# A change to a kernel

A Trainium2 kernel in raw Bass. Each change is traced through the code before it is run; then its result is given, and at the end why.

## The inputs

From the reference program:

~~~python
kernel_name = 'mk_conv_preact_d4_conv_nchw64_r2_539ff7'
~~~

The reference program's inputs, by name, type and shape:

~~~text
x: float32 [8, 32, 128, 128]
L0_conv_sigma: float32 []
L1_conv_proj_weight: float32 [32, 288]
L1_conv_proj_bias: float32 [32]
L1_conv_bn_gamma: float32 [32]
L1_conv_bn_beta: float32 [32]
L1_conv_scale_w: float32 [32, 32]
L1_conv_scale_b: float32 [32]
L2_conv_w_off: float32 [18, 32, 3, 3]
L2_conv_b_off: float32 [18]
L2_conv_gn_off_g: float32 [18]
L2_conv_gn_off_b: float32 [18]
L2_conv_w_dsc: float32 [32, 32, 9, 1]
L2_conv_b_dsc: float32 [32]
L2_conv_gn_g: float32 [32]
L2_conv_gn_b: float32 [32]
L3_conv_weight: float32 [32, 32, 3, 3]
L3_conv_bias: float32 [32]
L3_conv_offset_w: float32 [18, 32, 3, 3]
L3_conv_offset_b: float32 [18]
L3_conv_mod_w: float32 [9, 32, 3, 3]
L3_conv_mod_b: float32 [9]
~~~

## The kernel

This version passes the check below. Parts that the changes do not touch are left out, as marked.

~~~python
from contextlib import ExitStack
import concourse.bass as bass
from concourse import mybir
F32 = mybir.dt.float32
I32 = mybir.dt.int32
U32 = mybir.dt.uint32
ALU = mybir.AluOpType
ACT = mybir.ActivationFunctionType
AX = mybir.AxisListType
B, C, H, W = 8, 32, 128, 128
P = 128
GI = P // C
NG = B // GI
PX = H * W
BANK = 512
GN_EPS = 1e-5
class Space:
# ... lines 18 to 21 left out
    def sb(self, name, shape, dt=F32):
        return self.ctx.enter_context(self.nc.sbuf_tensor(f"{self.tag}_{name}", shape, dt))
    def ps(self, name, shape=(P, BANK), dt=F32):
        return self.ctx.enter_context(self.nc.psum_tensor(f"{self.tag}_{name}", list(shape), dt))
    def sem(self, name):
        self.sems.append(self.nc.alloc_semaphore(f"{self.tag}_{name}"))
        return self.sems[-1]
# ... lines 29 to 41 left out
SNAKE_TAPS = (0, 8, 1, 7, 2, 6, 3, 5)
# ... lines 43 to 50 left out
OFFS = GI * 18 + GI
def blur(nc, x, sigma, x1):
    NB = 16
    CH = B * C // NB
    COLS = NB * W
    Q = COLS // BANK
# ... lines 57 to 60 left out
    with ExitStack() as ctx:
# ... lines 62 to 69 left out
        half = s.sb("half", [P, Q, BANK])
# ... lines 71 to 73 left out
        term = s.sb("term", [P, P])
        sg = s.sb("sigma", [P, 1])
# ... lines 76 to 107 left out
        def _(sp):
            sp.dma_start(sg[:, :], bass.AP(tensor=sigma.tensor, offset=0, ap=[[0, P], [1, 1]])).then_inc(sigma_in, 16)
# ... lines 110 to 118 left out
        def _(pool):
# ... lines 120 to 123 left out
            def norm(t, slot, first):
                pool.wait_ge(rstd_ready, t + 1)
                pool.tensor_tensor(cen[slot][:, :, :], cen[slot][:, :, :], rstd[:, :].unsqueeze(2).to_broadcast((P, NB, W)),
                                   ALU.mult).then_inc(normed, 1)
            in_pairs(pool, CH, norm)
        @block.scalar
        def _(act):
            act.wait_ge(exp_in, 1)
            act.activation(g[:, :], ax2[:, :], ACT.Exp, scale=-0.5).then_inc(exp_done, 1)
            def store(t, slot):
                act.wait_ge(x1_ready, t + 1)
                act.dma_start(x1_v[:, bass.ds(t * NB, NB), :], xs[slot][:, :, :]).then_inc(stored[slot], 16)
            def chunk(t, slot, first):
# ... lines 137 to 143 left out
                act.activation(std[:, :], p_stat[:, 1, 0:NB], ACT.Sqrt, bias=eps[:, :]).then_inc(std_ready, 1)
                for q in range(Q):
# ... lines 146 to 148 left out
                    act.activation(half[:, q, :], p_half[q % 2][:, :], ACT.Copy).then_inc(half_copied, 1)
# ... lines 150 to 152 left out
        def _(dve):
# ... lines 154 to 167 left out
            dve.tensor_tensor(ax2[:, :], ax[:, :], ax[:, :], ALU.mult).then_inc(exp_in, 1)
# ... lines 169 to 186 left out
            def chunk(t, slot, first):
# ... lines 188 to 190 left out
                dve.tensor_reduce(rowsum[:, :], xs[slot][:, :, :], AX.X, ALU.add).then_inc(rowsum_ready, 1)
# ... lines 192 to 194 left out
                dve.tensor_tensor(cen[slot][:, :, :], xs[slot][:, :, :],
                                  p_stat[:, 0, 0:NB].unsqueeze(2).to_broadcast((P, NB, W)), ALU.subtract).then_inc(centred, 1)
                dve.wait_ge(squared, t + 1)
                dve.tensor_reduce(sqsum[:, :], squares[:, :, :], AX.X, ALU.add).then_inc(sqsum_ready, 1)
# ... lines 199 to 236 left out
class Kept:
    VECTORS = ['L1_conv_proj_bias', 'L1_conv_bn_gamma', 'L1_conv_bn_beta', 'L1_conv_scale_b', 'L2_conv_b_off',
               'L2_conv_gn_off_g', 'L2_conv_gn_off_b', 'L2_conv_b_dsc', 'L2_conv_gn_g', 'L2_conv_gn_b', 'L3_conv_bias']
    N_PAR = len(VECTORS) + 1
# ... lines 241 to 252 left out
        self.w_dsc = s.sb("w_dsc", [P, 9, P])
# ... lines 254 to 267 left out
def make_weights(nc, a, k):
# ... lines 269 to 271 left out
    with ExitStack() as ctx:
# ... lines 273 to 275 left out
        rows = s.sb("rows", [k.N_PAR, GI, 32])
# ... lines 277 to 287 left out
        def _(pool):
            pool.memset(rows[:, :, :], 0.0).then_inc(cleared, 1)
# ... lines 290 to 292 left out
        def _(sp):
            sp.dma_start(k.const[:, :], a["const"]).then_inc(const_in, 16)
            sp.wait_ge(cleared, 1)
            for i, name in enumerate(k.VECTORS + ['L3_conv_offset_b']):
                n = a[name].shape[0]
                sp.dma_start(rows[i:i + 1, :, 0:n], bass.AP(tensor=a[name].tensor, offset=0, ap=[[0, 1], [0, GI], [1, n]])).then_inc(rows_in, 16)
            sp.dma_start(rows[k.N_PAR - 1:k.N_PAR, :, 18:27],
                         bass.AP(tensor=a['L3_conv_mod_b'].tensor, offset=0, ap=[[0, 1], [0, GI], [1, 9]])).then_inc(rows_in, 16)
# ... lines 301 to 307 left out
        def _(dve):
# ... lines 309 to 313 left out
            dve.wait_ge(nat_in, 16 * GI * sum(len(j[1]) for j in jobs))
# ... lines 315 to 320 left out
        def _(pe):
            pe.wait_ge(const_in, 16)
            pe.wait_ge(rows_in, 16 * (k.N_PAR + 1))
            pe.transpose(tr[0][:, 0:k.N_PAR], rows[:, :, :].rearrange("v b o -> v (b o)"), k.ident[0:k.N_PAR, 0:k.N_PAR]).then_inc(turned, 1)
            pe.wait_ge(blocks, 2)
            for i, (n, t0, nt) in enumerate(turns, 1):
# ... lines 327 to 332 left out
        def _(act):
            act.wait_ge(turned, 1)
            act.activation(k.par[:, :], tr[0][:, 0:k.N_PAR], ACT.Copy).then_inc(copied, 1)
            for i, (n, t0, nt) in enumerate(turns, 1):
                act.wait_ge(turned, i + 1)
                act.activation(jobs[n][0][:, t0:t0 + nt, :].rearrange("p t o -> p (t o)"), tr[i % 4][:, 0:nt * P],
                               ACT.Copy).then_inc(copied, 1)
PAD = 4
HP = H + 2 * PAD
def gate_conv(nc, k, x1, g):
# ... lines 343 to 345 left out
    UR = BANK // W
    NU = H // UR
    with ExitStack() as ctx:
        s = Space(nc, ctx, f"gateconv{g}")
        xg = s.sb("x", [P, H, W])
        xn = s.sb("xn", [P, H + 2, W + 2])
# ... lines 352 to 354 left out
        hid = [s.sb(f"hid{i}", [P, BANK]) for i in range(2)]
# ... lines 356 to 373 left out
        def _(dve):
# ... lines 375 to 387 left out
            dve.scalar_tensor_tensor(k.norm1[:, g, 1:2], mv[:, 0:1], -1.0, k.norm1[:, g, 0:1], ALU.mult, ALU.mult).then_inc(coef_ready, 1)
            dve.wait_ge(normed, 1)
            dve.tensor_copy(xn[:, 1:H + 1, 0:1], xn[:, 1:H + 1, W:W + 1])
            link(dve.tensor_copy(xn[:, 1:H + 1, W + 1:W + 2], xn[:, 1:H + 1, 1:2]))
            dve.tensor_copy(xn[:, 0, :], xn[:, H, :])
            dve.tensor_copy(xn[:, H + 1, :], xn[:, 1, :]).then_inc(padded, 1)
            def stats(u, slot, first):
                dve.wait_ge(hid_ready, u + 1)
                dve.bn_stats(hst[:, bass.ds(u, 1), :].rearrange("p u s -> p (u s)"), hid[slot][:, :]).then_inc(hid_used, 1)
# ... lines 397 to 400 left out
        def _(act):
            act.wait_ge(var_ready, 1)
            act.activation(std[:, :], mv[:, 1:2], ACT.Sqrt, bias=k.eps[:, :]).then_inc(std_ready, 1)
            act.wait_ge(coef_ready, 1)
            act.activation(xn[:, 1:H + 1, 1:W + 1], xg[:, :, :], ACT.Identity, bias=k.norm1[:, g, 1:2],
                           scale=k.norm1[:, g, 0:1]).then_inc(normed, 1)
            def silu(u, slot, first):
# ... lines 408 to 410 left out
                act.activation(hid[slot][:, :], acc[slot][:, :], ACT.Silu, bias=k.vec('L1_conv_proj_bias')).then_inc(hid_ready, 1)
            in_pairs(act, NU, silu)
        @block.tensor
        def _(pe):
            pe.wait_ge(padded, 1)
            def conv(u, slot, first):
                if not first:
                    pe.wait_ge(hid_ready, u - 1)
                for t in range(9):
                    dy, dx = divmod(t, 3)
                    ins = pe.matmul(acc[slot][:, :], k.w_gate[:, t, :], xn[:, bass.ds(u * UR + dy, UR), dx:dx + W],
# ... lines 422 to 424 left out
def gate_scale(nc, k):
    with ExitStack() as ctx:
# ... lines 427 to 454 left out
        def _(act):
            act.wait_ge(var_in, 1)
            act.activation(std[:, :], mu[:, :], ACT.Sqrt, bias=k.eps[:, :], scale=1.0 / NG).then_inc(std_ready, 1)
            act.wait_ge(logits_ready, 1)
            act.activation(sig[:, :], p_log[:, 0:NG], ACT.Sigmoid, bias=k.vec('L1_conv_scale_b')).then_inc(sig_ready, 1)
        @block.vector
        def _(dve):
# ... lines 462 to 467 left out
            link(dve.tensor_reduce(mu[:, :], p_mean[:, 0:NG], AX.X, ALU.add))
            link(dve.tensor_scalar(mu[:, :], mu[:, :], 1.0 / NG, None, ALU.mult))
            link(dve.tensor_scalar(d[:, :], k.hidden[:, :, 0], mu[:, :], None, ALU.subtract))
            link(dve.tensor_tensor(e[:, :], d[:, :], d[:, :], ALU.mult))
            dve.tensor_tensor(e[:, :], e[:, :], k.hidden[:, :, 1], ALU.add).then_inc(spread_in, 1)
            dve.wait_ge(spread_ready, 1)
            dve.tensor_reduce(mu[:, :], p_var[:, 0:NG], AX.X, ALU.add).then_inc(var_in, 1)
            dve.wait_ge(std_ready, 1)
            link(dve.reciprocal(std[:, :], std[:, :]))
            link(dve.tensor_tensor(std[:, :], std[:, :], k.vec('L1_conv_bn_gamma'), ALU.mult))
            dve.tensor_scalar(pooled[:, :], d[:, :], std[:, :], k.vec('L1_conv_bn_beta'), ALU.mult, ALU.add).then_inc(pooled_ready, 1)
            dve.wait_ge(sig_ready, 1)
            link(dve.tensor_scalar(sig[:, :], sig[:, :], 0.1, None, ALU.add))
            dve.tensor_tensor(k.gate[:, :, :], k.norm1[:, :, :], sig[:, :].unsqueeze(2).to_broadcast((P, NG, 2)), ALU.mult)
def residual(nc, k, base, inner, func, scale, bias, result, xn, g):
    base_v, result_v = (t.rearrange("(g b) c h w -> g (b c) h w", g=NG)[g] for t in (base, result))
    UR = 8
    NU = H // UR
    HALF = UR // 2
    with ExitStack() as ctx:
# ... lines 488 to 505 left out
        def _(sp):
            for u in range(NU):
                if inner is not None:
# ... lines 509 to 513 left out
        def _(pool):
            for r in (PAD - 1, PAD + H):
                pool.memset(xn[:, r, PAD - 1:PAD + W + 1], 0.0)
            for c in (PAD - 1, PAD + W):
                pool.memset(xn[:, PAD:PAD + H, c:c + 1], 0.0)
# ... lines 519 to 523 left out
        def _(act):
            for u in range(NU):
                if inner is not None:
# ... lines 527 to 533 left out
                act.activation(act_out[u % 2][:, :, :], src, func, bias=bias, scale=scale).then_inc(act_ready, 1)
            act.wait_ge(var_ready, 1)
            act.activation(std[:, :], mv[:, 1:2], ACT.Sqrt, bias=k.eps[:, :]).then_inc(std_ready, 1)
            act.wait_ge(coef_ready, 1)
            act.activation(xn[:, PAD:PAD + H, PAD:PAD + W], xg[:, :, :], ACT.Identity, bias=coef[:, 1:2], scale=coef[:, 0:1])
        @block.vector
        def _(dve):
# ... lines 541 to 544 left out
                dve.wait_ge(chain, n[0])
            for u in range(NU):
                dve.wait_ge(loaded[u], 16)
                dve.wait_ge(act_ready, u + 1)
                v = xg[:, u * UR:(u + 1) * UR, :]
                dve.tensor_tensor(v, v, act_out[u % 2][:, :, :], ALU.add).then_inc(sum_ready, 1)
                dve.wait_ge(sum_ready, u + 1)
                for i in range(2):
                    ins = dve.bn_stats(st[:, 2 * u + i, :], xg[:, u * UR + i * HALF:u * UR + (i + 1) * HALF, :].rearrange("p h w -> p (h w)"))
            link(ins)
            dve.bn_aggr(mv[:, :], st[:, :, :].rearrange("p u s -> p (u s)")).then_inc(var_ready, 1)
# ... lines 556 to 561 stand in the diff
    TR = 8
    NT = H // TR
    with ExitStack() as ctx:
        s = Space(nc, ctx, f"snakeoff{g}")
        raw = s.sb("raw", [P, H, W])
        tanh = [s.sb(f"tanh{i}", [P, TR, W]) for i in range(2)]
        st = s.sb("stats", [P, NU, 6])
        mv = s.sb("mean_var", [P, 2])
        gm = s.sb("group_mean", [P, 1])
        d = s.sb("d", [P, 1])
        e = s.sb("e", [P, 1])
# ... lines 573 to 577 left out
        p_off = [s.ps(f"off{i}", [P, TR, 32]) for i in range(2)]
# ... lines 579 to 593 left out
        def _(pe):
            def conv(u, slot, first):
                if not first:
                    pe.wait_ge(raw_ready, u - 1)
                for t in range(9):
                    dy, dx = divmod(t, 3)
                    ins = pe.matmul(acc[slot][:, :], k.w_off2[:, t, :],
                                    xn[:, bass.ds(u * UR + (PAD - 1 + dy), UR), PAD - 1 + dx:PAD - 1 + dx + W],
# ... lines 602 to 617 left out
        def _(act):
            def evacuate(u, slot, first):
                act.wait_ge(conv_done, u + 1)
                act.activation(raw[:, bass.ds(u * UR, UR), :].rearrange("p h w -> p (h w)"), acc[slot][:, :], ACT.Identity,
                               bias=k.vec('L2_conv_b_off')).then_inc(raw_ready, 1)
            in_pairs(act, NU, evacuate)
            act.wait_ge(var_ready, 1)
            act.activation(std[:, :], p_var[:, 0:1], ACT.Sqrt, bias=k.eps[:, :]).then_inc(std_ready, 1)
            act.wait_ge(coef_ready, 1)
            def squash(t, slot, first):
                if not first:
                    act.wait_ge(sums_ready, t - 1)
                act.activation(tanh[slot][:, :, :], raw[:, bass.ds(t * TR, TR), :], ACT.Tanh, bias=coef[:, 1:2],
                               scale=coef[:, 0:1]).then_inc(tanh_ready, 1)
            in_pairs(act, NT, squash)
        @block.vector
        def _(dve):
# ... lines 635 to 639 left out
            def stats(u, slot, first):
                dve.wait_ge(raw_ready, u + 1)
                dve.bn_stats(st[:, bass.ds(u, 1), :].rearrange("p u s -> p (u s)"),
                             raw[:, bass.ds(u * UR, UR), :].rearrange("p h w -> p (h w)")).then_inc(stats_done, 1)
# ... lines 644 to 650 left out
            link(dve.tensor_tensor(d[:, :], d[:, :], d[:, :], ALU.mult))
            dve.tensor_tensor(e[:, :], d[:, :], mv[:, 1:2], ALU.add).then_inc(var_in, 1)
            dve.wait_ge(std_ready, 1)
            link(dve.reciprocal(std[:, :], std[:, :]))
            link(dve.tensor_tensor(coef[:, 0:1], std[:, :], k.vec('L2_conv_gn_off_g'), ALU.mult))
            link(dve.tensor_tensor(d[:, :], gm[:, :], coef[:, 0:1], ALU.mult))
            dve.tensor_tensor(coef[:, 1:2], k.vec('L2_conv_gn_off_b'), d[:, :], ALU.subtract).then_inc(coef_ready, 1)
            def keep(t, slot, first):
                dve.wait_ge(sums_ready, t + 1)
                dve.tensor_copy(off[:, bass.ds(t * TR, TR), :], p_off[slot][:, :, :]).then_inc(off_ready, 1)
            in_pairs(dve, NT, keep)
def snake(nc, k, xn, off, pre, g):
    UR = 8
    NU = H // UR
    COLS = UR * W
    REACH = [abs(t - 4) for t in SNAKE_TAPS]
# ... lines 667 to 684 stand in the diff
        diff = s.sb("diff", [P, DR, HP])
        dk = [s.sb(f"dk{i}", [P, DR, P]) for i in range(2)]
# ... lines 687 to 692 stand in the diff
        mv = s.sb("mean_var", [P, 2])
        gm = s.sb("group_mean", [P, 1])
        d = s.sb("d", [P, 1])
        e = s.sb("e", [P, 1])
        std = s.sb("std", [P, 1])
        p_d = [s.ps(f"d{i}") for i in range(2)]
        p_t = [s.ps(f"t{i}", [P, COLS]) for i in range(2)]
        p_o = s.ps("o", [P, COLS])
# ... lines 701 to 707 stand in the diff
        v_used = s.sem("v_used")
        p_ready = s.sem("p_ready")
        p_used = s.sem("p_used")
        t_ready = s.sem("t_ready")
        t_copied = s.sem("t_copied")
        w_done = s.sem("w_done")
        out_ready = s.sem("out_ready")
        out_copied = s.sem("out_copied")
        ob_stats = s.sem("ob_stats")
        stored = s.sem("stored")
        mean_in = s.sem("mean_in")
# ... lines 719 to 723 left out
        def units(eng, body):
            body(0, True, False)
            with eng.Fori(1, NU - 1) as u:
# ... lines 727 to 729 left out
        def _(sp):
            def store(u, first, last):
                sp.wait_ge(out_copied, u + 1)
                sp.dma_start(pre[:, bass.ds(u * UR, UR), :].rearrange("p h w -> p (h w)"), ob[:, :]).then_inc(stored, 16)
# ... lines 734 to 736 left out
        def _(pe):
            def turn_d(u, q, first):
                tap, n = SNAKE_TAPS[q], REACH[q]
                if q == 0:
                    pe.wait_ge(diff_ready, u + 1)
                for i, (r0, nr) in enumerate(GROUPS[q]):
                    G = first_g[q] + i
                    if not (first and G < 2):
                        pe.wait_ge(dk_copied, u * NG_ + (G - 1))
                    for r in range(nr):
                        ins = pe.transpose(p_d[G % 2][:, r * P:(r + 1) * P], diff[:, 4 - n + r0 + r, tap:tap + W], k.ident)
                    ins.then_inc(turned, 1)
# ... lines 749 to 776 stand in the diff
                    ins = pe.matmul(p_o[:, half * BANK:(half + 1) * BANK], k.w_dsc[:, SNAKE_TAPS[q], :],
                                    tk[q % 2][:, half * BANK:(half + 1) * BANK], start=False, stop=(q == NS - 1))
                ins.then_inc(w_done, 1)
            pe.wait_ge(padded, 1)
            turn_d(0, 0, True)
            def unit(u, first, last):
                for q in range(NS):
                    if q < NS - 1:
                        turn_d(u, q + 1, first)
                    elif not last:
                        turn_d(u + 1, 0, False)
                    add_products(u, q, first)
# ... lines 789 to 795 stand in the diff
            weigh(NU - 1, NS - 1)
            pe.wait_ge(mean_in, 1)
            pe.matmul(p_d[0][:, 0:1], k.quad_mean, mv[:, 0:1], start=True, stop=True).then_inc(mean_ready, 1)
            pe.wait_ge(var_in, 1)
            pe.matmul(p_d[1][:, 0:1], k.quad_mean, e[:, :], start=True, stop=True).then_inc(var_ready, 1)
        @block.scalar
        def _(act):
            def copy_d(u, q, first):
                if not (first and q < 2):
                    if q >= 2:
                        v, p = u * NV + first_v[q - 1], u * NP_ + first_p[q - 1]
                    else:
                        v, p = (u - 1) * NV + (first_v + [NV])[q + NS - 1], (u - 1) * NP_ + (first_p + [NP_])[q + NS - 1]
                    act.wait_ge(v_ready, v)
                    act.wait_ge(p_ready, p)
                for i, (r0, nr) in enumerate(GROUPS[q]):
                    G = first_g[q] + i
# ... lines 813 to 831 stand in the diff
                    if q < NS - 1:
# ... lines 833 to 839 stand in the diff
                        else:
                            copy_out_loop(u)
            def copy_out_loop(u):
                act.wait_ge(w_done, u * NS)
                act.wait_ge(stored, (u - 1) * 16)
                act.wait_ge(ob_stats, u - 1)
                act.activation(ob[:, :], p_o[:, :], ACT.Identity, bias=k.vec('L2_conv_b_dsc')).then_inc(out_copied, 1)
            units(act, unit)
# ... lines 848 to 875 stand in the diff
            n = [0]
            def link(ins):
                n[0] += 1
                ins.then_inc(chain, 1)
                dve.wait_ge(chain, n[0])
            dve.tensor_copy(xn[:, 0:PAD, PAD:PAD + W], xn[:, PAD:PAD + 1, PAD:PAD + W].to_broadcast((P, PAD, W)))
            link(dve.tensor_copy(xn[:, PAD + H:HP, PAD:PAD + W], xn[:, PAD + H - 1:PAD + H, PAD:PAD + W].to_broadcast((P, PAD, W))))
            dve.tensor_copy(xn[:, :, 0:PAD], xn[:, :, PAD:PAD + 1].to_broadcast((P, HP, PAD)))
            dve.tensor_copy(xn[:, :, PAD + W:HP], xn[:, :, PAD + W - 1:PAD + W].to_broadcast((P, HP, PAD))).then_inc(padded, 1)
            dve.wait_ge(padded, 1)
            def differences(u):
# ... lines 887 to 906 stand in the diff
                clips(u, slot)
                dve.wait_ge(clip_ready, u + 1)
                for q in range(NS):
                    if q == NS - 1 and not last:
                        dve.wait_ge(turned, u * NG_ + NG_)
# ... lines 912 to 924 stand in the diff
                unit(i * 2, 0, False)
# ... lines 926 to 931 stand in the diff
            dve.wait_ge(mean_in, 1)
            dve.wait_ge(mean_ready, 1)
            link(dve.tensor_copy(gm[:, :], p_d[0][:, 0:1]))
            link(dve.tensor_tensor(d[:, :], mv[:, 0:1], gm[:, :], ALU.subtract))
            link(dve.tensor_tensor(d[:, :], d[:, :], d[:, :], ALU.mult))
            dve.tensor_tensor(e[:, :], d[:, :], mv[:, 1:2], ALU.add).then_inc(var_in, 1)
            dve.wait_ge(std_ready, 1)
            link(dve.reciprocal(std[:, :], std[:, :]))
            link(dve.tensor_tensor(k.snake_gn[:, 0:1], std[:, :], k.vec('L2_conv_gn_g'), ALU.mult))
            link(dve.tensor_tensor(d[:, :], gm[:, :], k.snake_gn[:, 0:1], ALU.mult))
            dve.tensor_tensor(k.snake_gn[:, 1:2], k.vec('L2_conv_gn_b'), d[:, :], ALU.subtract)
def dcn_offsets(nc, k, xn, offs, g):
    UR = 8
    NU = H // UR
    K2 = 9
    with ExitStack() as ctx:
# ... lines 948 to 956 left out
        p_t = [s.ps(f"t{i}", [P, UR, GI, 32]) for i in range(2)]
# ... lines 958 to 969 left out
        def _(pe):
            def turn_back(u, slot, first):
# ... lines 972 to 974 left out
                for r in range(UR):
                    ins = pe.transpose(p_t[slot][:, r, :, :].rearrange("p b o -> p (b o)"), cm[slot][:, r, :], k.ident)
                ins.then_inc(turned, 1)
            def conv(u, slot, first):
                if not first:
                    pe.wait_ge(cm_ready, u - 1)
                for half in range(2):
                    for t in range(9):
                        dy, dx = divmod(t, 3)
                        ins = pe.matmul(acc[slot][:, half * BANK:(half + 1) * BANK], k.w_off3[:, t, :],
                                        xn[:, bass.ds(u * UR + (4 * half + PAD - 1 + dy), 4), PAD - 1 + dx:PAD - 1 + dx + W],
# ... lines 986 to 1003 left out
        def _(act):
            def bias(u, slot, first):
# ... lines 1006 to 1008 left out
                act.activation(cm[slot][:, :, :].rearrange("p h w -> p (h w)"), acc[slot][:, :], ACT.Identity, bias=k.bias3).then_inc(cm_ready, 1)
            def sigmoid(u, slot, first):
# ... lines 1011 to 1013 left out
                act.activation(sig[slot][:, :, :, :], p_t[slot][:, :, :, 18:27], ACT.Sigmoid).then_inc(sig_ready, 1)
            bias(0, 0, True)
            bias(1, 1, True)
            sigmoid(0, 0, True)
            bias(2, 0, False)
            sigmoid(1, 1, True)
            bias(3, 1, False)
            with act.Fori(2, NU // 2) as i:
                sigmoid(i * 2 - 2, 0, False)
                bias(i * 2, 0, False)
                sigmoid(i * 2 - 1, 1, False)
                bias(i * 2 + 1, 1, False)
# ... lines 1026 to 1028 left out
        def _(dve):
            def unit(u, slot, first):
                dve.wait_ge(sig_ready, u + 1)
                o = p_t[slot][:, :, :, 0:18]
                dve.tensor_reduce(msum[slot][:, :, :], sig[slot][:, :, :, :], AX.X, ALU.add).then_inc(msum_ready, 1)
                dve.tensor_reduce(far[:, bass.ds(u, 1)], o, AX.XYZ, ALU.max, apply_absolute_value=True)
# ... lines 1035 to 1038 left out
                dve.tensor_scalar(keep[slot][:, :, GI * 18:OFFS], msum[slot][:, :, :], 1.0 / K2, None, ALU.mult).then_inc(keep_ready, 1)
# ... lines 1040 to 1047 left out
        def _(sp):
            def store(u, slot, first):
                sp.wait_ge(keep_ready, u + 1)
                sp.dma_start(offs[bass.ds(u * UR, UR), :, :].rearrange("h w f -> w h f"), keep[slot][:, :, :]).then_inc(stored[slot], 16)
# ... lines 1052 to 1054 left out
def dcn_gather(nc, k, xn, offs, table, x3, out, g):
    x3_v, out_v = (t.rearrange("(g b) c h w -> g (b c) h w", g=NG)[g] for t in (x3, out))
    table_v = table.rearrange("(b h w) c -> b w h c", b=GI, h=H)
    UR = 4
    NU = H // UR
    with ExitStack() as ctx:
# ... lines 1061 to 1069 left out
        def rows(eng, n, body):
            body(0, True)
            with eng.Fori(1, n) as u:
                body(u, False)
        @block.scalar
        def _(act):
            def stage(u, first):
                if not first:
                    act.wait_ge(turned, u)
                act.activation(win[:, :, :], xn[:, bass.ds(u * UR + PAD, UR), PAD:PAD + W], ACT.Copy).then_inc(win_ready, 1)
            rows(act, NU, stage)
        @block.tensor
        def _(pe):
# ... lines 1083 to 1089 left out
            rows(pe, NU, turn_rows)
        @block.vector
        def _(dve):
# ... lines 1093 to 1097 left out
            rows(dve, NU, copy)
        @block.sync
        def _(sp):
            def store(u, first):
                sp.wait_ge(tb_ready, u + 1)
                for b in range(GI):
                    sp.dma_start(table_v[b, :, bass.ds(u * UR, UR), :], tb[:, :, b * C:(b + 1) * C]).then_inc(stored, 16)
            rows(sp, NU, store)
# ... lines 1106 to 1108 left out
def gather_rows(nc, k, offs, table, x3_v, out_v, tag, h0, n_rows):
    K2 = 9
    with ExitStack() as ctx:
        s = Space(nc, ctx, f"gather{tag}")
        off = s.sb("off", [P, OFFS])
# ... lines 1114 to 1129 left out
        near = [s.sb(f"near{i}", [P, 4, GI, C]) for i in range(3)]
        prod = s.sb("prod", [P, 4, GI, C])
        half = s.sb("half", [P, 2, P])
        samp = [s.sb(f"samp{i}", [P, P]) for i in range(2)]
        tk = [s.sb(f"tk{i}", [P, P]) for i in range(2)]
        p_t = [s.ps(f"t{i}") for i in range(2)]
        p_o = s.ps("o")
# ... lines 1137 to 1146 left out
        w_done = s.sem("w_done")
# ... lines 1148 to 1153 left out
        def rows(eng, body):
            body(0, True)
            with eng.Fori(1, n_rows) as h:
                body(h, False)
        @block.sync
        def _(sp):
            def load(h, first):
                if not first:
                    sp.wait_ge(index_ready, h)
                sp.dma_start(off[:, :], offs[bass.ds(h + h0, 1), :, :].rearrange("h w f -> (h w) f")).then_inc(loaded, 16)
                if not first:
                    sp.wait_ge(ob_ready, h)
                sp.dma_start(xr[:, :], x3_v[:, bass.ds(h + h0, 1), :].rearrange("p h w -> p (h w)")).then_inc(x3_loaded, 16)
                sp.wait_ge(ob_ready, h + 1)
                sp.dma_start(out_v[:, bass.ds(h + h0, 1), :].rearrange("p h w -> p (h w)"), ob[:, :]).then_inc(stored, 16)
# ... lines 1169 to 1188 left out
        def _(dve):
            dve.wait_ge(iota_done, 2)
            dve.memset(row[:, :], float(h0)).then_inc(chain, 1)
# ... lines 1192 to 1235 left out
            def row_of(h, first):
# ... lines 1237 to 1240 left out
                for t in range(K2):
# ... lines 1242 to 1247 left out
                    dve.tensor_tensor(half[:, :, :].rearrange("p s (b c) -> p s b c", b=GI), prod[:, 0:2, :, :], prod[:, 2:4, :, :],
                                      ALU.add).then_inc(half_ready, 1)
# ... lines 1250 to 1254 left out
                    dve.tensor_tensor(samp[t % 2][:, :], half[:, 0, :], half[:, 1, :], ALU.add).then_inc(samp_ready, 1)
                dve.wait_ge(w_done, h * K2 + K2)
# ... lines 1257 to 1259 left out
                dve.scalar_tensor_tensor(ob[:, :], p_o[:, 0:W], k.vec('L3_conv_bias'), xr[:, :], ALU.add, ALU.add).then_inc(ob_ready, 1)
            rows(dve, row_of)
        @block.tensor
        def _(pe):
            def row_of(h, first):
                for t in range(K2):
# ... lines 1266 to 1270 left out
                    pe.transpose(p_t[t % 2][:, 0:P], samp[t % 2][:, :], k.ident).then_inc(turned, 1)
# ... lines 1272 to 1274 left out
                    pe.matmul(p_o[:, 0:W], k.w_dcn[:, t, :], tk[t % 2][:, :], start=(t == 0), stop=(t == K2 - 1)).then_inc(w_done, 1)
            rows(pe, row_of)
        @block.scalar
        def _(act):
            def row_of(h, first):
                for t in range(K2):
                    act.wait_ge(turned, h * K2 + (t + 1))
                    if t == 0 and not first:
                        act.wait_ge(w_done, h * K2)
                    elif t >= 2 or not first:
                        act.wait_ge(w_done, h * K2 + (t - 1))
                    act.activation(tk[t % 2][:, :], p_t[t % 2][:, 0:P], ACT.Copy).then_inc(tk_ready, 1)
            rows(act, row_of)
def dcn_dense(nc, k, xn, offs, x3, out, g):
    x3_v, out_v = (t.rearrange("(g b) c h w -> g (b c) h w", g=NG)[g] for t in (x3, out))
    UR = 8
    NU = H // UR
    COLS = UR * W
    K2 = 9
    HB = UR * GI
    WR = UR + 2
    GROUPS = [(i, min(4, 3 * WR - i)) for i in range(0, 3 * WR, 4)]
    NG_ = len(GROUPS)
    ON_POOL = [(0, 1), (2,)]
    ON_DVE = [(3, 4), (5,), (6,), (7,), (8,)]
    MV, MP = len(ON_DVE), len(ON_POOL)
    NV, NP_ = MV * K2, MP * K2
    RV, RP = 3, 2
    PAIRS_V, PAIRS_P = sum(len(x) == 2 for x in ON_DVE), sum(len(x) == 2 for x in ON_POOL)
    assert NG_ % 2 == 0 and NV % RV == 0 and NP_ % RP == 0
    with ExitStack() as ctx:
# ... lines 1306 to 1308 left out
        off = [s.sb(f"off{i}", [P, UR, OFFS]) for i in range(2)]
# ... lines 1310 to 1312 left out
        prod_v = [s.sb(f"prod_v{i}", [P, UR, P]) for i in range(RV)]
        prod_p = [s.sb(f"prod_p{i}", [P, UR, P]) for i in range(RP)]
        more_v = s.sb("more_v", [P, UR, P])
        more_p = s.sb("more_p", [P, UR, P])
        tk = [s.sb(f"tk{i}", [P, COLS]) for i in range(2)]
        xr = s.sb("x3", [P, COLS])
        p_w = [s.ps(f"w{i}") for i in range(2)]
        p_t = [s.ps(f"t{i}", [P, COLS]) for i in range(2)]
        p_o = s.ps("o", [P, COLS])
# ... lines 1322 to 1328 left out
        v_pair = s.sem("v_pair")
        p_pair = s.sem("p_pair")
        v_ready = s.sem("v_ready")
        v_used = s.sem("v_used")
        p_ready = s.sem("p_ready")
        p_used = s.sem("p_used")
        t_copied = s.sem("t_copied")
        w_done = s.sem("w_done")
# ... lines 1337 to 1341 left out
        def _(sp):
            def unit(u, slot, first, last):
                if not first:
                    sp.wait_ge(weights_ready, u - 1)
                sp.dma_start(off[slot][:, :, :], offs[bass.ds(u * UR, UR), :, :].rearrange("h w f -> w h f")).then_inc(off_in[slot], 16)
                if not (first and slot == 0):
                    finish(u - 1)
                sp.dma_start(xr[:, :], x3_v[:, bass.ds(u * UR, UR), :].rearrange("p h w -> p (h w)")).then_inc(x3_in, 16)
            def finish(u):
                sp.wait_ge(out_done, u + 1)
                sp.dma_start(out_v[:, bass.ds(u * UR, UR), :].rearrange("p h w -> p (h w)"), xr[:, :]).then_inc(stored, 16)
# ... lines 1353 to 1356 left out
        def _(act):
            def stage(u):
                act.activation(win[:, :, :], xn[:, bass.ds(u * UR + (PAD - 1), WR), PAD - 1:PAD + W + 1], ACT.Copy).then_inc(win_ready, 1)
            def copy_rows(u, slot, i):
                act.wait_ge(turned, u * NG_ + (i + 1))
                r0, nr = GROUPS[i]
                act.activation(xw[slot][:, r0:r0 + nr, :].rearrange("p r c -> p (r c)"), p_w[i % 2][:, 0:nr * P], ACT.Copy).then_inc(xw_copied, 1)
# ... lines 1364 to 1366 left out
            def unit(u, slot, first, last):
                if not last:
                    act.wait_ge(turned, u * NG_ + NG_)
                    stage(u + 1)
                    if not (first and slot == 0):
                        act.wait_ge(v_ready, u * NV)
                        act.wait_ge(p_ready, u * NP_)
                for t in range(K2):
                    if t < NG_ and not last:
                        copy_rows(u + 1, 1 - slot, t)
                    act.wait_ge(v_used, u * NV + (t + 1) * MV)
                    act.wait_ge(p_used, u * NP_ + (t + 1) * MP)
                    if not (first and slot == 0 and t < 2):
                        act.wait_ge(w_done, u * K2 + (t - 1))
                    ts = (slot + t) % 2
                    act.activation(tk[ts][:, :], p_t[ts][:, :], ACT.Copy).then_inc(t_copied, 1)
            in_pairs_last(act, NU, unit)
        @block.tensor
        def _(pe):
            def turn_rows(u, i, first):
# ... lines 1387 to 1389 left out
                if not (first and i < 2):
                    pe.wait_ge(xw_copied, u * NG_ + (i - 1))
# ... lines 1392 to 1395 left out
            def weigh(u, t, ts, first):
                pe.wait_ge(t_copied, u * K2 + (t + 1))
# ... lines 1398 to 1402 left out
                ins.then_inc(w_done, 1)
            for i in range(NG_):
                turn_rows(0, i, True)
            def unit(u, slot, first, last):
                for t in range(K2):
# ... lines 1408 to 1410 left out
                    if not (first and slot == 0 and t < 2):
                        pe.wait_ge(t_copied, u * K2 + (t - 1))
                    at, total = 0, MV + MP
                    for m_all, n0, ring, ready, used in ((MV, t * MV, prod_v, v_ready, v_used), (MP, t * MP, prod_p, p_ready, p_used)):
                        for m in range(m_all):
                            pe.wait_ge(ready, u * (m_all * K2) + (n0 + m + 1))
# ... lines 1417 to 1419 left out
                            ins.then_inc(used, 1)
# ... lines 1421 to 1428 left out
        def multiply(eng, u, slot, t, groups, n0, per, ring, more, ready, pair, pairs, used, fresh):
            p0 = 0
            for m, terms in enumerate(groups):
                N = n0 + m
                if not (fresh and N < len(ring)):
                    eng.wait_ge(used, u * per + (N - len(ring) + 1))
                for i, d in enumerate(terms):
                    dy, dx = divmod(d, 3)
                    rows = xw[slot][:, dx * WR + dy:dx * WR + dy + UR, :].rearrange("p r (b c) -> p (r b) c", b=GI)
                    f = weight[:, t, d, :].unsqueeze(2).to_broadcast((P, HB, C))
                    o = (ring[N % len(ring)] if i == 0 else more)[:, :, :]
                    ins = eng.tensor_tensor(o.rearrange("p r (b c) -> p (r b) c", b=GI), rows, f, ALU.mult)
                if len(terms) == 2:
                    p0 += 1
                    ins.then_inc(pair, 1)
                    eng.wait_ge(pair, u * (pairs * K2) + (t * pairs + p0))
                    o = ring[N % len(ring)][:, :, :]
                    ins = eng.tensor_tensor(o, o, more[:, :, :], ALU.add)
                ins.then_inc(ready, 1)
        @block.gpsimd
        def _(pool):
            def unit(u, slot, first, last):
                pool.wait_ge(weights_ready, u + 1)
                pool.wait_ge(xw_copied, u * NG_ + NG_)
# ... lines 1453 to 1456 left out
        def _(dve):
# ... lines 1458 to 1477 left out
            def make_weights_(u, slot, fresh):
                if not fresh:
                    dve.wait_ge(p_ready, u * NP_)
                    dve.wait_ge(v_ready, u * NV)
# ... lines 1482 to 1485 left out
            def finish(u):
                dve.wait_ge(w_done, u * K2 + K2)
                dve.wait_ge(x3_in, u * 16 + 16)
                dve.scalar_tensor_tensor(xr[:, :], p_o[:, :], k.vec('L3_conv_bias'), xr[:, :], ALU.add, ALU.add).then_inc(out_done, 1)
            make_hats(0, 0)
            def unit(u, slot, first, last):
                fresh = first and slot == 0
                make_weights_(u, slot, fresh)
                dve.wait_ge(weights_ready, u + 1)
                dve.wait_ge(xw_copied, u * NG_ + NG_)
# ... lines 1496 to 1503 left out
def build(nc, a, out):
# ... lines 1505 to 1510 left out
    with ExitStack() as ctx:
# ... lines 1512 to 1517 left out
        xn = ctx.enter_context(nc.sbuf_tensor("xn", [P, HP, HP], F32))
        for g in range(NG):
            residual(nc, k, x1, None, ACT.Silu, k.gate[:, g, 0:1], k.gate[:, g, 1:2], x2, xn, g)
            with nc.sbuf_tensor(f"snake_off{g}", [P, H, 32], F32) as off:
# ... lines 1522 to 1539 left out
        for slot, tap in enumerate(SNAKE_TAPS):
# ... lines 1541 to 1560 left out
~~~

## The check

Each version is built for the chip and then run in the instruction-level simulator with its race detector on. The run must end, and the outputs must be finite and agree with the reference within bounds. A version can fail by a data race, a semaphore race, a deadlock, NaN or inf, wrong values, a read of memory that it has not written, or a refusal by the build. The simulator fills memory that was never written with NaN and refuses most reads of bytes that still belong to an earlier tile. The race detector takes semaphore waits and drains, with what follows from them, as order. Queue order serves between TensorE's matmuls and transposes, except in the row-tile case below; on another engine it does not order a compute instruction's write after an earlier compute instruction's read, whatever the distance. It also counts as data races, when nothing orders them, two engines on one PSUM bank and 32-partition quadrant, reads included; two matmuls from different row tiles of one tiling mode into one bank and quadrant; and two Pool instructions in which different Q7 cores both read or both write the same 16 partitions, the cores being counted from each operand's start partition. A wait on an engine's compute instruction covers its earlier compute instructions. Most reads of SBUF or PSUM bytes last written under another tensor's name are refused, padding included.

## Change 1, to the kernel above

~~~diff
--- before.py
+++ after.py
@@ -556,6 +556,23 @@
             dve.wait_ge(std_ready, 1)
             link(dve.reciprocal(coef[:, 0:1], std[:, :]))
             dve.scalar_tensor_tensor(coef[:, 1:2], mv[:, 0:1], -1.0, coef[:, 0:1], ALU.mult, ALU.mult).then_inc(coef_ready, 1)
+def schedule(groups):
+    steps, ready, late = [], {}, None
+    for m, terms in enumerate(groups):
+        for i, term in enumerate(terms):
+            steps.append((True, m, i, term))
+            if late is not None:
+                steps.append((False, late, 0, None))
+                ready[late] = len(ready)
+                late = None
+        if len(terms) == 2:
+            late = m
+        else:
+            ready[m] = len(ready)
+    if late is not None:
+        steps.append((False, late, 0, None))
+        ready[late] = len(ready)
+    return steps, ready
 def snake_offsets(nc, k, xn, off, g):
     UR = BANK // W
     NU = H // UR
@@ -667,18 +684,20 @@
     NS = len(SNAKE_TAPS)
     DR = UR + 7
     GROUPS = [[(r, min(4, UR - 1 + 2 * n - r)) for r in range(0, UR - 1 + 2 * n, 4)] for n in REACH]
-    ON_POOL = [2, 2, 2, 2, 2, 1, 1, 0]
-    ON_DVE = [2 * n - m for n, m in zip(REACH, ON_POOL)]
-    NV, NP_, NG_ = sum(ON_DVE), sum(ON_POOL), sum(len(x) for x in GROUPS)
+    POOL_TERMS = {4: [((0, 0), (1, 0)), ((0, 1),)], 3: [((0, 0), (1, 0)), ((0, 1),)], 2: [((0, 0),)], 1: [((0, 0),)]}
+    DVE_TERMS = {4: [((1, 1), (0, 2)), ((1, 2), (0, 3)), ((1, 3),)], 3: [((1, 1), (0, 2)), ((1, 2),)],
+                 2: [((1, 0), (0, 1)), ((1, 1),)], 1: [((1, 0),)]}
+    ON_POOL = [POOL_TERMS[n] for n in REACH]
+    ON_DVE = [DVE_TERMS[n] for n in REACH]
+    for n in REACH:
+        assert sorted(sum(POOL_TERMS[n] + DVE_TERMS[n], ())) == [(sg, j) for sg in (0, 1) for j in range(n)]
+    NV, NP_, NG_ = (sum(len(x) for x in y) for y in (ON_DVE, ON_POOL, GROUPS))
+    PAIRS_V, PAIRS_P = (sum(len(m) == 2 for x in y for m in x) for y in (ON_DVE, ON_POOL))
     RV, RP = 4, 2
     assert NV % RV == 0 and NP_ % RP == 0 and NG_ % 2 == 0
-    first_v = [sum(ON_DVE[:q]) for q in range(NS)]
-    first_p = [sum(ON_POOL[:q]) for q in range(NS)]
+    first_v = [sum(len(x) for x in ON_DVE[:q]) for q in range(NS)]
+    first_p = [sum(len(x) for x in ON_POOL[:q]) for q in range(NS)]
     first_g = [sum(len(x) for x in GROUPS[:q]) for q in range(NS)]
-    def terms(q):
-        n = REACH[q]
-        order = [(sg, j) for j in range(n) for sg in (0, 1)]
-        return order[:ON_POOL[q]], order[ON_POOL[q]:]
     BASE_J = [0, 8, 14, 18]
     with ExitStack() as ctx:
         s = Space(nc, ctx, f"snake{g}")
@@ -687,6 +706,10 @@
         clip = [s.sb(f"clip{i}", [P, 2, 20, UR, GI]) for i in range(2)]
         prod_v = [s.sb(f"prod_v{i}", [P, UR, P]) for i in range(RV)]
         prod_p = [s.sb(f"prod_p{i}", [P, UR, P]) for i in range(RP)]
+        more_v = [s.sb(f"more_v{i}", [P, UR, P]) for i in range(2)]
+        more_p = [s.sb(f"more_p{i}", [P, UR, P]) for i in range(2)]
+        relu = s.sb("relu", [P, 2, 20, UR, GI])
+        minus = s.sb("minus", [P, 4])
         tk = [s.sb(f"tk{i}", [P, COLS]) for i in range(2)]
         ob = s.sb("ob", [P, COLS])
         st = s.sb("stats", [P, 2 * NU, 6])
@@ -701,7 +724,11 @@
         chain = s.sem("vector_chain")
         padded = s.sem("padded")
         diff_ready = s.sem("diff_ready")
+        minus_ready = s.sem("minus_ready")
+        relu_ready = s.sem("relu_ready")
         clip_ready = s.sem("clip_ready")
+        v_pair = s.sem("v_pair")
+        p_pair = s.sem("p_pair")
         turned = s.sem("turned")
         dk_copied = s.sem("dk_copied")
         v_ready = s.sem("v_ready")
@@ -749,28 +776,22 @@
             def add_products(u, q, first):
                 if not (first and q < 2):
                     pe.wait_ge(t_copied, u * NS + (q - 1))
-                pool_terms, dve_terms = terms(q)
-                total = 2 * REACH[q]
-                at = 0
-                for engine, n_terms, n0, ring, ready, used in (("v", len(dve_terms), first_v[q], prod_v, v_ready, v_used),
-                                                               ("p", len(pool_terms), first_p[q], prod_p, p_ready, p_used)):
-                    per = NV if engine == "v" else NP_
-                    for m in range(n_terms):
+                at, total = 0, len(ON_DVE[q]) + len(ON_POOL[q])
+                for groups, n0, per, ring, ready, used in ((ON_DVE[q], first_v[q], NV, prod_v, v_ready, v_used),
+                                                           (ON_POOL[q], first_p[q], NP_, prod_p, p_ready, p_used)):
+                    for m in range(len(groups)):
                         pe.wait_ge(ready, u * per + (n0 + m + 1))
                         for r in range(UR):
                             ins = pe.matmul(p_t[q % 2][:, r * W:(r + 1) * W], ring[(n0 + m) % len(ring)][:, r, :], k.ident,
-                                            start=(at == 0 and r % 4 == 0), stop=(at == total - 1 and r % 4 == 3), is_transpose=True,
-                                            skip_group_check=False)
+                                            start=(at == 0 and r % 4 == 0), stop=(at == total - 1 and r % 4 == 3), is_transpose=True)
                         ins.then_inc(used, 1)
                         at += 1
-                return ins
-            def middle_taps(u, first):
+            def middle_tap(u, first):
                 if not first:
                     pe.wait_ge(out_copied, u)
                 for half in range(2):
-                    for t in range(9):
-                        pe.matmul(p_o[:, half * BANK:(half + 1) * BANK], k.w_dsc[:, t, :],
-                                  xn[:, bass.ds(u * UR + (PAD + 4 * half), 4), t:t + W], start=(t == 0), stop=False)
+                    pe.matmul(p_o[:, half * BANK:(half + 1) * BANK], k.w_dsc[:, 4, :],
+                              xn[:, bass.ds(u * UR + (PAD + 4 * half), 4), 4:4 + W], start=True, stop=False)
             def weigh(u, q):
                 pe.wait_ge(t_copied, u * NS + (q + 1))
                 for half in range(2):
@@ -789,7 +810,7 @@
                     if q == 0 and not first:
                         weigh(u - 1, NS - 1)
                     if q == 1:
-                        middle_taps(u, first)
+                        middle_tap(u, first)
                     if q > 0:
                         weigh(u, q - 1)
             units(pe, unit)
@@ -813,19 +834,24 @@
                     act.wait_ge(turned, u * NG_ + (G + 1))
                     act.activation(dk[q % 2][:, r0:r0 + nr, :].rearrange("p r c -> p (r c)"), p_d[G % 2][:, 0:nr * P],
                                    ACT.Copy).then_inc(dk_copied, 1)
-            def copy_t(u, q, first):
-                m = q + 1
-                act.wait_ge(v_used, u * NV + (first_v + [NV])[q + 1])
-                act.wait_ge(p_used, u * NP_ + (first_p + [NP_])[q + 1])
-                if not (first and q < 2):
-                    act.wait_ge(w_done, u * NS + (q - 1))
-                act.activation(tk[q % 2][:, :], p_t[q % 2][:, :], ACT.Copy).then_inc(t_copied, 1)
+            def relus(u, first):
+                if not first:
+                    act.wait_ge(clip_ready, u)
+                for sg in range(2):
+                    for j in range(4):
+                        w = 2 * (4 - j)
+                        ins = act.activation(relu[:, sg, BASE_J[j]:BASE_J[j] + w, :, :],
+                                             off[:, bass.ds(u * UR, UR), 0:w * GI].rearrange("p r (s b) -> p s r b", b=GI),
+                                             ACT.Relu, bias=minus[:, j:j + 1], scale=1.0 if sg == 0 else -1.0)
+                ins.then_inc(relu_ready, 1)
             def copy_out(u, first):
                 act.wait_ge(w_done, u * NS + NS)
                 if not first:
                     act.wait_ge(stored, u * 16)
                     act.wait_ge(ob_stats, u)
                 act.activation(ob[:, :], p_o[:, :], ACT.Identity, bias=k.vec('L2_conv_b_dsc')).then_inc(out_copied, 1)
+            act.wait_ge(minus_ready, 4)
+            relus(0, True)
             copy_d(0, 0, True)
             def unit(u, first, last):
                 for q in range(NS):
@@ -833,7 +859,8 @@
                         copy_d(u, q + 1, first)
                     elif not last:
                         copy_d(u + 1, 0, False)
-                    copy_t(u, q, first)
+                    if q == 1 and not last:
+                        relus(u + 1, False)
                     if q == 0 and not first:
                         if last:
                             copy_out(u - 1, False)
@@ -848,28 +875,45 @@
             copy_out(NU - 1, False)
             act.wait_ge(var_ready, 1)
             act.activation(std[:, :], p_d[1][:, 0:1], ACT.Sqrt, bias=k.eps[:, :]).then_inc(std_ready, 1)
-        def product(eng, out_ap, slot, q, sg, j, on_vector):
+        def multiply(eng, u, slot, q, groups, n0, per, ring, more, ready, pair, pairs, pairs0, used, fresh, between):
             n = REACH[q]
-            r = n + j if sg == 0 else n - 1 - j
-            rows = dk[q % 2][:, r:r + UR, :].rearrange("p r (b c) -> p (r b) c", b=GI)
-            f = clip[slot][:, sg, BASE_J[j] + q, :, :].rearrange("p r b -> p (r b)").unsqueeze(2).to_broadcast((P, UR * GI, C))
-            o = out_ap[:, :, :].rearrange("p r (b c) -> p (r b) c", b=GI)
-            if on_vector and j:
-                return eng.scalar_tensor_tensor(o, f, float(-j if sg == 0 else j), rows, ALU.add, ALU.mult)
-            return eng.tensor_tensor(o, f, rows, ALU.mult)
+            steps, number = schedule(groups)
+            p0 = 0
+            for at, (is_product, m, i, term) in enumerate(steps):
+                if at == (len(steps) + 1) // 2:
+                    between()
+                N = n0 + number[m]
+                place = ring[N % len(ring)]
+                if not is_product:
+                    eng.wait_ge(pair, u * pairs + (pairs0 + p0))
+                    eng.tensor_tensor(place[:, :, :], place[:, :, :], more[(pairs0 + p0) % 2][:, :, :], ALU.add).then_inc(ready, 1)
+                    continue
+                if i == 0 and not (fresh and N < len(ring)):
+                    eng.wait_ge(used, u * per + (N - len(ring) + 1))
+                if i == 1:
+                    p0 += 1
+                sg, j = term
+                r = n + j if sg == 0 else n - 1 - j
+                rows = dk[q % 2][:, r:r + UR, :].rearrange("p r (b c) -> p (r b) c", b=GI)
+                f = clip[slot][:, sg, BASE_J[j] + q, :, :].rearrange("p r b -> p (r b)").unsqueeze(2).to_broadcast((P, UR * GI, C))
+                o = (place if i == 0 else more[(pairs0 + p0) % 2])[:, :, :].rearrange("p r (b c) -> p (r b) c", b=GI)
+                ins = eng.tensor_tensor(o, f, rows, ALU.mult)
+                if i == 1:
+                    ins.then_inc(pair, 1)
+                elif len(groups[m]) == 1:
+                    ins.then_inc(ready, 1)
+            if len(steps) == 1:
+                between()
+        def pairs_before(groups, q):
+            return sum(len(m) == 2 for x in groups[:q] for m in x)
         @block.gpsimd
         def _(pool):
             def unit(u, slot, first):
                 pool.wait_ge(clip_ready, u + 1)
                 for q in range(NS):
-                    for m, (sg, j) in enumerate(terms(q)[0]):
-                        assert j == 0
-                        N = first_p[q] + m
-                        if m == 0:
-                            pool.wait_ge(dk_copied, u * NG_ + first_g[q] + len(GROUPS[q]))
-                        if not (first and slot == 0 and N < RP):
-                            pool.wait_ge(p_used, u * NP_ + (N - RP + 1))
-                        product(pool, prod_p[N % RP], slot, q, sg, j, False).then_inc(p_ready, 1)
+                    pool.wait_ge(dk_copied, u * NG_ + (first_g[q] + len(GROUPS[q])))
+                    multiply(pool, u, slot, q, ON_POOL[q], first_p[q], NP_, prod_p, more_p, p_ready, p_pair, PAIRS_P,
+                             pairs_before(ON_POOL, q), p_used, first and slot == 0, lambda: None)
             in_pairs(pool, NU, unit)
         @block.vector
         def _(dve):
@@ -887,20 +931,29 @@
                 dve.tensor_tensor(diff[:, :, :], xn[:, bass.ds(u * UR + 1, DR), :], xn[:, bass.ds(u * UR, DR), :],
                                   ALU.subtract).then_inc(diff_ready, 1)
             def clips(u, slot):
+                dve.wait_ge(relu_ready, u + 1)
                 for sg in range(2):
-                    for j in range(4):
-                        w = 2 * (4 - j)
-                        lo, hi = (float(j), float(j + 1)) if sg == 0 else (float(-j - 1), float(-j))
-                        ins = dve.tensor_scalar(clip[slot][:, sg, BASE_J[j]:BASE_J[j] + w, :, :],
-                                                off[:, bass.ds(u * UR, UR), 0:w * GI].rearrange("p r (s b) -> p s r b", b=GI), lo, hi, ALU.max, ALU.min)
+                    ins = dve.tensor_scalar(clip[slot][:, sg, :, :, :], relu[:, sg, :, :, :], 1.0, 1.0 if sg == 0 else -1.0,
+                                            ALU.min, ALU.mult)
                 ins.then_inc(clip_ready, 1)
+            def add_x(u, q, first):
+                dve.wait_ge(v_used, u * NV + (first_v + [NV])[q + 1])
+                dve.wait_ge(p_used, u * NP_ + (first_p + [NP_])[q + 1])
+                if not (first and q < 2):
+                    dve.wait_ge(w_done, u * NS + (q - 1))
+                tap = SNAKE_TAPS[q]
+                dve.tensor_tensor(tk[q % 2][:, :].rearrange("p (r w) -> p r w", w=W), p_t[q % 2][:, :].rearrange("p (r w) -> p r w", w=W),
+                                  xn[:, bass.ds(u * UR + PAD, UR), tap:tap + W], ALU.add).then_inc(t_copied, 1)
             def stats(u):
                 dve.wait_ge(out_copied, u + 1)
                 for i in range(2):
                     ins = dve.bn_stats(st[:, bass.ds(2 * u + i, 1), :].rearrange("p u s -> p (u s)"), ob[:, i * BANK:(i + 1) * BANK])
                 ins.then_inc(ob_stats, 1)
+            for j in range(4):
+                dve.memset(minus[:, j:j + 1], float(-j)).then_inc(minus_ready, 1)
             differences(0)
             def unit(u, slot, first, last=False):
+                fresh = first and slot == 0
                 if not (first and slot == 0):
                     if not first:
                         dve.wait_ge(p_ready, (u - 1) * NP_)
@@ -912,13 +965,14 @@
                         differences(u + 1)
                     if q == 3 and not (first and slot == 0):
                         stats(u - 1)
-                    for m, (sg, j) in enumerate(terms(q)[1]):
-                        N = first_v[q] + m
-                        if m == 0:
-                            dve.wait_ge(dk_copied, u * NG_ + first_g[q] + len(GROUPS[q]))
-                        if not (first and slot == 0 and N < RV):
-                            dve.wait_ge(v_used, u * NV + (N - RV + 1))
-                        product(dve, prod_v[N % RV], slot, q, sg, j, True).then_inc(v_ready, 1)
+                    dve.wait_ge(dk_copied, u * NG_ + (first_g[q] + len(GROUPS[q])))
+                    def between():
+                        if q > 0:
+                            add_x(u, q - 1, fresh)
+                        elif not fresh:
+                            add_x(u - 1, NS - 1, False)
+                    multiply(dve, u, slot, q, ON_DVE[q], first_v[q], NV, prod_v, more_v, v_ready, v_pair, PAIRS_V,
+                             pairs_before(ON_DVE, q), v_used, fresh, between)
             unit(0, 0, True)
             unit(1, 1, True)
             with dve.Fori(1, NU // 2 - 1) as i:
@@ -926,6 +980,7 @@
                 unit(i * 2 + 1, 1, False)
             unit(NU - 2, 0, False)
             unit(NU - 1, 1, False, True)
+            add_x(NU - 1, NS - 1, False)
             stats(NU - 1)
             dve.wait_ge(ob_stats, NU)
             dve.bn_aggr(mv[:, :], st[:, :, :].rearrange("p u s -> p (u s)")).then_inc(mean_in, 1)
~~~

### Trace

1. Hunks, in order.
   - `schedule(groups)` is new. It turns term groups into steps (product or sum) and numbers the groups in `ready`.
   - The term tables, `NV`, `NP_`, `PAIRS_V`, `PAIRS_P`, `first_v` and `first_p` are redefined, and `terms(q)` goes.
   - SBUF gains `more_v` and `more_p` (two each), `relu` and `minus`. Semaphores gain `minus_ready`, `relu_ready`, `v_pair` and `p_pair`.
   - PE: `add_products` walks groups. `middle_taps` becomes `middle_tap`, with tap 4 only.
   - ACT: `copy_t` goes and `relus` comes.
   - `product` becomes `multiply`, used by Pool and DVE with `prod_v`/`prod_p`, `more`, `pair`, `ready` and `used`.
   - DVE: `clips` reads `relu`; `add_x` writes `tk` from `p_t` and `xn`; the `minus` memsets are added; `between` places `add_x`; a final `add_x` follows the last unit.

2. Counts. `REACH` is [4,4,3,3,2,2,1,1].
   - DVE groups per tap are 3,3,2,2,2,2,1,1, so `NV` = 16 and 16 % `RV` = 0.
   - Pool groups are 2,2,2,2,1,1,1,1, so `NP_` = 12 and 12 % `RP` = 0.
   - Transposed row groups: 15, 13, 11 and 9 rows in fours give 4, 4, 3 and 3, so `NG_` = 28, which is even.
   - Pairs: DVE 2+2+1+1+1+1 = 8, Pool 4. Both are even, so `more[(pairs0 + p0) % 2]` keeps its parity across units.
   - The sorted-terms assert holds. For n=4, Pool has (0,0),(1,0),(0,1) and DVE has the other five. n=3, 2 and 1 are complete likewise.

3. Does the new clip arithmetic match the old? For sg 0, `relu(off - j)` limited to 1 equals clip(off, j, j+1) - j, which the old code formed by adding -j. For sg 1, `relu(-off - j)` limited to 1 and times -1 equals clip(off, -j-1, -j) + j. Each `j` fills w = 8, 6, 4, 2 slots from 0, 8, 14, 18, which is all 20, so `relu` is fully written before `clips` reads it. The four `minus` memsets each increment `minus_ready`, and ACT waits for 4. This closes.

4. Is `relu` overwritten too early? `relus(u + 1, False)` waits `clip_ready` at u+1, which unit u's second `tensor_scalar` raises after the first. `clips(u)` waits `relu_ready` at u+1. One buffer suffices, closed by `act.wait_ge(clip_ready, u)`.

5. Does dropping eight middle taps lose values? The old code accumulated the unshifted pixels through every tap's weights. Now `add_x` adds `xn[..., tap:tap + W]` into `tk` before `weigh`, and `middle_tap` keeps tap 4, which `SNAKE_TAPS` lacks. The sum is the same. `add_x` has one PSUM input and one SBUF input, which is legal on VectorE under the Trainium skill's PSUM page (at most one tensor input from PSUM). Its `v_used` and `p_used` waits cover every transpose of the tap, and the `w_done` wait frees `tk[q % 2]`. This closes.

6. Can `between` deadlock? At DVE tap q, halfway through the steps, `add_x(u, q-1)` waits for PE to have used tap q-1. PE's `add_products(u, q-1)` comes before `weigh(u, q-2)`, whose `t_copied` comes from DVE tap q-1. For n=1 there is one step, (1+1)//2 = 1 is never reached as `at`, and the trailing `if len(steps) == 1` calls it. ACT's `copy_out(u - 1)` needs `weigh(u-1, 7)`, fed by `add_x(u-1, 7)` in DVE tap 0. No cycle appears.

7. Is `more` reused before its reader ends? On DVE, tap 0 runs: product of group 0, second product into `more[0]` (pair 1), product of group 1, sum 0, second product into `more[1]` (pair 2), product of group 2, sum 1. Sum 1 waits `pair` at 2, and that instruction was issued after sum 0, so the wait covers sum 0's read of `more[0]`. The next write to `more[0]`, in tap 1, comes after that wait. Pool's pairs alternate in the same way. This closes.

8. Do `ready` increments follow the numbers that `schedule` gives? Run it on the n=4 DVE groups.
   - m=0: (T,0,0), (T,0,1), late=0.
   - m=1: (T,1,0), then (F,0) with `ready[0]`=0, then (T,1,1), late=1.
   - m=2: (T,2,0), then (F,1) with `ready[1]`=1; only then `ready[2]`=2.

   So the steps run ... (T,2,0), (F,1). In `multiply` a single-term group increments at its product: `elif len(groups[m]) == 1: ins.then_inc(ready, 1)`. The pair group increments at its sum. The `v_ready` sequence in unit 0, tap 0 is therefore sum 0 → 1, product of group 2 → 2, sum 1 → 3. Group 2's product goes to `prod_v[2]`, and sum 1 writes `prod_v[1]`.

9. What does PE read at 2? `pe.wait_ge(ready, u * per + (n0 + m + 1))` with m=1 waits for 2 and then reads `ring[1]` = `prod_v[1]`. The value 2 comes from the product into `prod_v[2]`. Sum 1 still has to wait on `pair` and write `place` = `prod_v[1]` in place. Nothing orders PE's read against that write: PE's wait covers DVE only up to (T,2,0), and sum 1 waits only on `v_pair`.

10. Could another wait cover it? The eight n=4 steps have `between` at index 4, before (T,1,1). In unit 0 tap 0 it does nothing, and later its waits concern the previous tap. The `used` wait for group 2 stands before its product and concerns slots four back. For m=2 PE waits for 3, which does cover sum 1, but the m=1 transposes have already been issued. Nothing closes this.

11. Pool shows the same fault. For n=4, [pair, single] gives (T,0,0), (T,0,1), (T,1,0), (F,0), numbered `ready[0]`=0 and `ready[1]`=1. `p_ready` goes to 1 at the single product into `prod_p[1]`, and sum 0 into `prod_p[0]` raises it to 2. PE waits for 1 and reads `prod_p[0]` while sum 0 is unordered with it. For n=3, DVE [pair, single] behaves the same. Only all-single lists, or a list ending in a pair, escape.

12. Is it another class first? `v_ready` is raised by DVE alone, in its program order, so the increments themselves are fixed in order and a semaphore race is not the natural report. The values would also be wrong when PE reads the partial product, but the race detector meets the unordered pair at unit 0, tap 0, far ahead of the output comparison.

13. Space. `snake` grows by four 4096-byte buffers, 5120 for `relu` and 16 for `minus`, 21520 bytes in all. The named buffers: `diff` 8160, `dk` 15360, `clip` 10240, `prod_v` 16384, `prod_p` 8192, `tk` 8192, `ob` 4096, `st` 768, which with the growth is 92912. `xn` 73984 and `off` 16384 bring it to 183280. Five weight sets of 4608, if all are shaped like `w_dsc`, give 206320 of about 212,800. The rest of `Kept` lies in lines left out, so the total cannot be finished; the printed lines show no overflow.

14. Weighing. The mismatch of steps 8 to 11 is met in the first unit on both DVE and Pool, and on any schedule no edge orders the sum's write with PE's read. Space is a lesser, unproven risk. The forecast is a data race between PE's transposes of `prod_v[1]`/`prod_p[0]` and the in-place pair sums.

Verdict before the run: it fails with a data race (chance of passing: 3 in 100).

### Result

The version failed with a data race.

~~~text
RaceCondition: Single-core race (core 0)
READ(snake0_prod_v1) without proper synchronization with prior op WRITE(snake0_prod_v1) which is DVE instruction #475, but this READ is only synchronized with DVE instructions through #474.
Prior Instruction I-4468 : DVE TensorTensor wait:S[snake0_v_pair]>=2 out=[dt.float32@snake0_prod_v1_set:[[1024, 128], [1, 1024]]] in=[dt.float32@snake0_prod_v1_set:[[1024, 128], [1, 1024]], dt.float32@snake0_more_v0_set:[[1024, 128], [1, 1024]]] op=AluOpType.add  update:S[snake0_v_ready]++1
Current Instruction I-2410 :  PE Matmult wait:S[snake0_v_ready]>=2 out=[dt.float32@snake0_t0_set:[[1024, 128], [1, 128]]] in=[dt.float32@kept_const_set:[[544, 128], [1, 128]], dt.float32@snake0_prod_v1_set:[[1024, 128], [1, 128]]] start_tensor_calc=False stop_tensor_calc=False is_transpose=True tile_size=(128, 128) tile_position=(0, 0) 
~~~

## Trying a fix

Steps 8 and 9 found this: PE I-2410, waiting `v_ready` >= 2, reads `prod_v1`, while DVE #475 (I-4468), the pair sum, still writes it; the wait covers only #474. A single group must be numbered at its product, where it increments; this also mends Pool's case in step 11.

~~~diff
--- before.py
+++ after.py
@@ -562,4 +562,6 @@
         for i, term in enumerate(terms):
             steps.append((True, m, i, term))
+            if len(terms) == 1:
+                ready[m] = len(ready)
             if late is not None:
                 steps.append((False, late, 0, None))
@@ -568,6 +570,4 @@
         if len(terms) == 2:
             late = m
-        else:
-            ready[m] = len(ready)
     if late is not None:
         steps.append((False, late, 0, None))
~~~

Numbers now follow the increments: DVE n=4 gets 0, 2, 1 and each [pair, single] list gets 1, 0, so every count names a finished slot. Pool's first product now waits `p_used` at `n0`, but PE reaches that from earlier taps alone, and DVE's largest wait is `n0 - 1`, so no cycle appears. Group counts and space stay the same. A hidden second fault in left-out lines is the main risk. Chance of passing: 90 in 100.

The patched version passed the check.

The run confirms the new numbering on DVE and Pool, and no second fault showed; the patched version was not run on a chip. The patch cures the fault and adds no wait instruction. It gives up a little slack: in each [pair, single] list the pair's first product, and in DVE's n=4 list the second pair's first product, now waits for one more used slot, except where the `fresh` test skips the wait. `schedule` serves both engines, so no other place needs mending.

## Why change 1 failed

The deciding rule comes from the code: the k-th increment must belong to the slot numbered k-1, because PE takes the slots in number order and counts them by `ready`. Before the change, each product carried its own increment in issue order, so slot and count agreed.

A chip would be harmed too. The Trainium skill's architecture page says engines synchronize only through semaphores, so PE may transpose the first product before its pair is added.

The trace in hindsight. Steps 8 and 9 decided it and named the very pair reported.

Step 7, "second product into `more[0]` (pair 1)", is false. `p0` is raised first, so pair 1 uses `more[1]` and pair 2 `more[0]`, as the message's `more_v0` with `v_pair` >= 2 shows; its closing argument survives the swap. Step 10, "The eight n=4 steps", is false: five products and two sums make seven, and index 4 is still right. Step 11, "a list ending in a pair, escape", is false for [pair, single, pair], a list not used here.

Step 11's Pool race follows from the code, but no message reported it; the patched version's numbering removes it. Step 13's total rests on left-out lines; that the kernel built and ran settles the space doubt.

To carry over. When a change delays a pair's sum behind the next group's product and numbers ring slots separately, list the increments in issue order and check that the k-th one belongs to the slot the consumer reads at k, especially for a single group after a pair.
